# A change to a kernel

A Trainium2 kernel in raw Bass. Each change is traced through the code before it is run; then its result is given, and at the end why.

## The inputs

From the reference program:

~~~python
kernel_name = 'mk_seq_postln_d1_jaxref_r4_80ed1f'
_drawn_inputs = setup_inputs
def setup_inputs(seed: int=0):
    np.random.seed(seed)
    _w = jnp.asarray
    def _L0_attn_setup():
        import jax, jax.numpy as jnp
        import numpy as np
        N_HEADS = 16
        WINDOW = 128
        EPS = 1e-06
        NEG_INF = -1e+30
        def _l2norm(t):
            n = jnp.sqrt(jnp.sum(t * t, axis=-1, keepdims=True))
            return t / jnp.maximum(n, EPS)
        key = jax.random.key(seed)
        ks = jax.random.split(key, 5)
        B, T, D = (2, 512, 256)
        scale = 1.0 / np.sqrt(D)
        return {'x': jax.random.normal(ks[0], (B, T, D), dtype=jnp.float32), 'Wq': jax.random.normal(ks[1], (D, D), dtype=jnp.float32) * scale, 'Wk': jax.random.normal(ks[2], (D, D), dtype=jnp.float32) * scale, 'Wv': jax.random.normal(ks[3], (D, D), dtype=jnp.float32) * scale, 'Wo': jax.random.normal(ks[4], (D, D), dtype=jnp.float32) * scale}
    _L0_attn_in = _L0_attn_setup()
    def _L0_ffn_setup():
        import jax, jax.numpy as jnp
        import numpy as np
        def _binarize(w):
            alpha = jax.lax.stop_gradient(jnp.mean(jnp.abs(w), axis=1, keepdims=True))
            bw = alpha * jnp.sign(w)
            return w + jax.lax.stop_gradient(bw - w)
        key = jax.random.key(seed)
        k1, k2, k3, k4, k5 = jax.random.split(key, 5)
        D, H = (256, 1024)
        x = jax.random.normal(k1, (64, 196, D), dtype=jnp.float32)
        w1 = jax.random.normal(k2, (H, D), dtype=jnp.float32) * 0.02
        b1 = jax.random.normal(k3, (H,), dtype=jnp.float32) * 0.02
        w2 = jax.random.normal(k4, (D, H), dtype=jnp.float32) * 0.02
        b2 = jax.random.normal(k5, (D,), dtype=jnp.float32) * 0.02
        return {'x': x, 'w1': w1, 'b1': b1, 'w2': w2, 'b2': b2}
    _L0_ffn_in = _L0_ffn_setup()
    _d = {'L0_attn_x': _L0_attn_in['x'], 'L0_attn_Wq': _L0_attn_in['Wq'], 'L0_attn_Wk': _L0_attn_in['Wk'], 'L0_attn_Wv': _L0_attn_in['Wv'], 'L0_attn_Wo': _L0_attn_in['Wo'], 'L0_ffn_w1': _L0_ffn_in['w1'], 'L0_ffn_b1': _L0_ffn_in['b1'], 'L0_ffn_w2': _L0_ffn_in['w2'], 'L0_ffn_b2': _L0_ffn_in['b2']}
    _x0 = _d['L0_attn_x']
    _d['L0_attn_x'] = jax.random.normal(jax.random.fold_in(jax.random.key(seed), 1), (1, 4096, 256), dtype=_x0.dtype)
    del _x0
    return _d
def setup_inputs(seed=0):
    import zlib
    import numpy as np
    out = dict(_drawn_inputs(seed))
    spreads = {}
    factors = {'L0_ffn_b1': 8.0, 'L0_ffn_b2': 2.923}
    for name, (base, spread) in spreads.items():
        noise = np.random.default_rng([zlib.crc32(name.encode()), seed]).standard_normal(out[name].shape)
        drawn = base * np.exp(spread * noise) if base else spread * noise
        out[name] = jnp.asarray(drawn.astype(out[name].dtype))
    for name, factor in factors.items():
        out[name] = (out[name] * factor).astype(out[name].dtype)
    return out
~~~

## The kernel

This version passes the check below. Parts that the changes do not touch are left out, as marked.

~~~python
import math
from contextlib import ExitStack
import numpy as np
import concourse.bass as bass
from concourse import mybir
F32 = mybir.dt.float32
F16 = mybir.dt.float16
I32 = mybir.dt.int32
ALU = mybir.AluOpType
ACT = mybir.ActivationFunctionType
AX = mybir.AxisListType
P = 128
D = 256
DC = D // P
T = 4096
NB = T // P
H = 16
HD = D // H
XS = 4
CH = 4
NC = H // CH
HID = 1024
# ... lines 23 to 29 stand in the diff
QK_SCALE = 2.0 ** 10
FADE_ZERO = 72
SLOPES = [2.0 ** (-8.0 * h / (H - 1)) for h in range(H)]
# ... lines 33 to 56 left out
    before = HIDDEN_BANKS + HIDDEN_BANKS[:at]
    return next(n for n in range(1, len(before) + 1) if before[-n] == HIDDEN_BANKS[at])
def count(sem_engine, sem, value):
    if isinstance(value, int) and value <= 0:
        return
    sem_engine.wait_ge(sem, value)
# ... lines 63 to 66 left out
def build(nc, x, xT, wqkvT, woT, w1, w1T, b1c, w2T, b2, out):
    with ExitStack() as ctx:
        def sb(name, shape, dt=F32):
            return ctx.enter_context(nc.sbuf_tensor(name, shape, dt))
        def sem(name):
            return ctx.enter_context(nc.semaphore(name))
        wqkv = sb("wqkv", [P, DC, 3 * D])
        wo = sb("wo", [P, DC, D])
        w1_nat = sb("w1_nat", [P, HC, D])
# ... lines 76 to 95 left out
        resid = sb("resid", [P, NB, D])
# ... lines 97 to 103 left out
        qkn = sb("qkn", [P, 2, 2 * D])
        parts = sb("parts", [P, 2, 2 * H, 4, HD], F16)
# ... lines 106 to 112 left out
        mv = sb("mv", [P, 2])
        yparts = sb("yparts", [P, 2, 2, DC, GB, P], F16)
        yT = sb("yT", [P, 2, 2, DC, GB, P], F16)
        mv_late = sb("mv_late", [P, LATE, 2])
        late_rstd, zvar, power = sb("late_rstd", [P, LATE]), sb("zvar", [P, LATE]), sb("power", [P, LATE])
# ... lines 118 to 141 left out
        def in_psum(i, next3):
            return next3 and (not isinstance(i, int) or i >= 0)
        def root_parts(i, next3):
            return parts_in_psum if in_psum(i, next3) else (half[:], nt_a[:], nt_b[:])
        ZBANKS, LAST_ZBANKS = (0, 1, 0, 1), (0, 1, 2, 3)
        LAST_HALVES = 3, 4
        turned_at, bound_at, mean_at = ps[0:1, VO, D:D + P], ps[:, VO, D + P:D + P + 1], ps[:, VO, 0:D]
        x_in = [sem(f"x_in_{n}") for n in range(XS)]
        wqk_in = [sem(f"wqk_in_{k}") for k in range(DC)]
# ... lines 151 to 157 stand in the diff
        fade_made = sem("fade_made")
        qkproj_done, sq_done, ss_done, newton, qkn_done = (
            sem(n) for n in ("qkproj_done", "sq_done", "ss_done", "newton", "qkn_done"))
        first_high, first_low = sem("first_high"), sem("first_low")
        hi_done, lo_done, parts_ready = sem("hi_done"), sem("lo_done"), sem("parts_ready")
        qk_in = [sem("qk_in_even"), sem("qk_in_odd")]
        v_done, v_ready = sem("v_done"), sem("v_ready")
        s_done, exp_done, cut_ready = sem("s_done"), sem("exp_done"), sem("cut_ready")
        pv_done, sums_turned = sem("pv_done"), sem("sums_turned")
        rden_done, onorm_done = sem("rden_done"), sem("onorm_done")
        ot_ready, wo_done = sem("ot_ready"), sem("wo_done")
        resid_done, stats_done, aggr_done, ln_seed = (
            sem(n) for n in ("resid_done", "stats_done", "aggr_done", "ln_seed"))
        prep, w2_summed = sem("prep"), sem("w2_summed")
        sgn_ready, bias_ready, means_done = sem("sgn_ready"), sem("bias_ready"), sem("means_done")
        own_cut = sem("own_cut")
        abs_done = sem("abs_done")
        bound_done, bound_turned, bound_max_done, bound_all = (
            sem(n) for n in ("bound_done", "bound_turned", "bound_max_done", "bound_all"))
# ... lines 177 to 183 stand in the diff
        zrooted, z_ready = sem("zrooted"), sem("z_ready")
        end_rooted, end_root = sem("end_rooted"), sem("end_root")
        zlast_sum, rows_by_act, last_row = sem("zlast_sum"), sem("rows_by_act"), sem("last_row")
        stored = [sem("stored_even"), sem("stored_odd")]
        block = ctx.enter_context(nc.Block())
        @block.sync
        def _(sp):
            def load_block(n, slot):
                count(sp, v_done, n - XS + 1)
                sp.dma_start(xt[:, slot], xT[n]).then_inc(x_in[slot], 16)
                sp.dma_start(resid[:, n, :], x[n]).then_inc(x_in[slot], 16)
            def turn_parts(n, s):
                scored, doubled = (n - 2) * NC, n + 1
                if not isinstance(n, int):
# ... lines 198 to 205 stand in the diff
            for n in range(DC):
                sp.dma_start(wqkv[:, n, 0:2 * D], wqkvT[:, n, 0:2 * D]).then_inc(wqk_in[n], 16)
                sp.dma_start(xt[:, n], xT[n]).then_inc(x_in[n], 16)
            for n in range(DC, XS):
                sp.dma_start(xt[:, n], xT[n]).then_inc(x_in[n], 16)
            sp.dma_start(wqkv[:, :, 2 * D:3 * D], wqkvT[:, :, 2 * D:3 * D]).then_inc(wv_in, 16)
            sp.dma_start(w2_t, w2T).then_inc(w2_in, 16)
# ... lines 213 to 219 left out
            sp.dma_start(wo[:], woT).then_inc(wo_in, 16)
            load_block(XS + 3, 3)
            for n in range(2):
                sp.dma_start(resid[:, n, :], x[n]).then_inc(first_resid[0], 16)
            turn_parts(XS, 0)
            for n in range(2, XS):
                sp.dma_start(resid[:, n, :], x[n]).then_inc(first_resid[1], 16)
# ... lines 227 to 230 left out
            with sp.Fori(0, NB // XS - 5) as t:
# ... lines 232 to 234 left out
            for dst, src in ((bias1, b1c), (bias2, b2)):
                sp.dma_start(dst[:], src).then_inc(bias_in, 16)
            for s in range(XS):
                cols = slice(s * HID // XS, s * HID // XS + HID // XS)
                turn_parts(NB - 3 * XS + s, s)
                load_block(NB - 2 * XS + s, s)
                sp.dma_start(w1_t[:, :, cols], w1T[:, :, cols]).then_inc(w1t_in, 16)
            for s in range(XS):
# ... lines 243 to 249 stand in the diff
                    low, used = sp.to_reg(low), sp.to_reg(used)
                sp.wait_ge(wv_in, 16)
                sp.wait_ge(ylo_done, low)
                count(sp, h_done, used if not isinstance(n, int) or n > 1 else 0)
                sp.dma_start_transpose(yT[:, par].rearrange("p a k b t -> p (a k b) t"),
# ... lines 255 to 260 left out
            def store_group(g, par):
                sp.wait_ge(z_ready, g * GB + GB)
                sp.dma_start(out[g], resid_group[:, g]).then_inc(stored[par], 16)
# ... lines 264 to 270 left out
            sp.wait_ge(z_ready, (NG - 3) * GB + 2)
            sp.wait_ge(rows_by_act, 2)
            sp.dma_start(out[NG - 3], resid_group[:, NG - 3]).then_inc(stored[1], 16)
            sp.wait_ge(rows_by_act, 2 + GB)
            sp.dma_start(out[NG - 2], resid_group[:, NG - 2]).then_inc(stored[0], 16)
            sp.wait_ge(rows_by_act, 2 + GB + 2)
            sp.dma_start(out[NG - 1, :, 0:2, :], resid_group[:, NG - 1, 0:2, :]).then_inc(stored[1], 16)
            sp.wait_ge(last_row, 2)
            sp.dma_start(out[NG - 1, :, 2:4, :], resid_group[:, NG - 1, 2:4, :]).then_inc(stored[1], 16)
            for par in range(2):
                sp.wait_ge(stored[par], 16 * NG // 2 + 16 * par)
        @block.tensor
        def _(pe):
            def scores(i, c, par, slot, both):
# ... lines 285 to 294 left out
                for t in range(2):
                    for hp in range(2):
                        row = slice(64 * hp, 64 * hp + 64)
                        queries = qkT[row, 2 * c + t]
                        for half, (first, last) in enumerate(windows):
                            keys = slice(P // 2 * half, P // 2 * half + P // 2)
                            if both and slot == 0:
                                first, last, moving = 0, 2 * P, queries[:, XS - 1::1 - XS, :]
# ... lines 303 to 361 left out
            def step(i, slot, out=True, pv=True, next1=True, next3=True, both=True, early=False,
                     amid=None, before_values=None, behind=None):
                par = slot % 2
                scores(i, 0, par, slot, both)
                scores(i, 1, par, slot, both)
                if amid:
                    amid()
                if next3:
                    project_qk(i + 3, (slot + 3) % XS)
                if out:
                    project_out(i - 4, par)
                if before_values:
                    before_values()
                if next1 and not early:
                    project_v(i + 1, (slot + 1) % XS)
                scores(i, 2, par, slot, both)
                scores(i, 3, par, slot, both)
                if early:
                    project_v(i + 1, (slot + 1) % XS)
                if behind:
                    behind()
                if pv:
                    for c in range(NC):
                        weighted_sum(i - 2, c, (slot - 2) % XS)
# ... lines 386 to 418 left out
            def hidden(n, k, par):
# ... lines 420 to 428 left out
                elif isinstance(n, int) and n == 1:
                    used = FIRST_BANKS + HIDDEN_BANKS[HC:HC + k]
# ... lines 431 to 434 left out
                else:
                    pe.wait_ge(hlo_done, n * HC + k - bank_age(par * HC + k) + 1)
                if k == 0:
                    pe.wait_ge(y_in[par], (n - par) * 8 + 16)
                for m, (a, c) in enumerate((a, c) for a in range(2) for c in range(DC)):
                    mm = nc.tensor.matmul(ps[:, bank, :], sgn1[:, c, P * k:P * k + P], yT[:, par, a, c, :, :],
                                          start=(m == 0), stop=(m == 2 * DC - 1))
# ... lines 442 to 448 stand in the diff
                    count(pe, zscaled, g * GB + b - 1)
                if isinstance(g, int) and g == 0:
                    if b == 0:
# ... lines 452 to 455 left out
                for m, (a, k) in enumerate((a, k) for a in range(2) for k in range(HC)):
                    if b == 0 and a == 0:
                        pe.wait_ge(hhi_done, high_count(g, k))
                    if b == 0 and a == 1:
                        pe.wait_ge(hlo_done, g * HC + k + 1)
                    mm = nc.tensor.matmul(ps[:, banks[b], 0:D], hid[par][:, a, k, P * b:P * b + P], sgn2[:, k, :],
                                          start=(m == 0), stop=(m == 2 * HC - 1))
# ... lines 463 to 531 left out
        def _(act):
# ... lines 533 to 541 left out
            def high_halves(n, par, first=False):
                act.wait_ge(qkn_done, n + 1)
                count(act, qk_in[par], 8 * (n - 2 - par) + 16 if not isinstance(n, int) or n >= 2 else 0)
                src = qkn[:, par, :].rearrange("p (h d) -> p h d", d=HD)
# ... lines 546 to 551 left out
            def double(n, par):
                done = n + 1
                if not isinstance(n, int):
                    done = act.to_reg(done)
                act.wait_ge(lo_done, done)
                nc.scalar.activation(parts[:, par, 0:H, 2:4, :], parts[:, par, 0:H, 0:2, :],
                                     ACT.Copy).then_inc(parts_ready, 1)
            def step(i, slot, next2=True, next3=True, ln=True, both=True, norm=True, high_first=False,
                     squares_first=False, doubled=True, before_rows=None, amid=None, tail=None):
                par = slot % 2
                own, near = OWN_AT[slot], NEAR_AT[par]
                at = slice(near, own + 1, own - near)
                def exps(c):
                    act.wait_ge(s_done, i * NC + c + 1)
                    if c == 0:
                        count(act, pv_done, i - 2)
                    banks = ps[:, SC + 2 * (c % 2):SC + 2 * (c % 2) + 2, :]
                    if both:
                        to = prob[:, at, CH * c:CH * c + CH, :].rearrange("p s h q -> p h s q")
                        scored = banks.rearrange("p b (t s q) -> p (b t) s q", t=2, s=2)
                    else:
                        to = prob[:, own, CH * c:CH * c + CH, :]
                        scored = banks.rearrange("p b (t q) -> p (b t) q", t=2)[:, :, P:2 * P]
                    nc.scalar.activation(to, scored, ACT.Exp, scale=QK_SCALE ** -2).then_inc(exp_done, 1)
                if high_first:
                    high_halves(i + 2, par)
                exps(0)
                exps(1)
                if next2 and not high_first and not squares_first:
                    high_halves(i + 2, par)
                if next3:
                    squares(i + 3, 1 - par)
                if before_rows:
                    before_rows()
                if squares_first:
                    high_halves(i + 2, par)
                if amid:
                    amid()
                exps(2)
                exps(3)
                if norm and (next3 or ln):
                    norm_of(i, next3, ln)
                if next2 and doubled:
                    double(i + 2, par)
                if tail:
                    tail()
            def norm_of(i, next3, ln):
                base, cols = norm_base(i, next3), norm_columns(next3, ln)
# ... lines 600 to 602 left out
            def signs2(quarter):
                rows = slice(quarter * HC // GB, quarter * HC // GB + HC // GB)
                act.wait_ge(w2_in, 16)
                nc.scalar.activation(sgn2[:, rows, :], w2_t[:, rows, :], ACT.Sign).then_inc(sgn_ready, 1)
            def signs1(quarter):
                cols = slice(quarter * HID // GB, quarter * HID // GB + HID // GB)
                act.wait_ge(w1t_in, 16 * XS)
                nc.scalar.activation(sgn1[:, :, cols], w1_t[:, :, cols], ACT.Sign).then_inc(sgn_ready, 1)
# ... lines 611 to 616 left out
            high_halves(0, 0, first=True)
            norm_of(-2, True, False)
            squares(2, 0)
            high_halves(1, 1, first=True)
            norm_of(-1, True, False)
            signs2(0)
            signs2(1)
            step(0, 0, ln=False, both=False, high_first=True, doubled=False)
# ... lines 625 to 633 stand in the diff
                nc.scalar.activation(yparts[:, par, 0, :, b, :], resid4[:, n * GB + b, :, :], ACT.Copy).then_inc(yhi_done, 1)
            def gelu_of(n, k, par):
                act.wait_ge(h_done, n * HC + k + 1)
# ... lines 637 to 639 left out
            def high_hidden(n, k, par):
                act.wait_ge(gelu_done, n * HC + k + 1)
                nc.scalar.activation(hid[par][:, 0, k, :], ps[:, hidden_bank(n, k, par), :], ACT.Copy,
                                     scale=h_scale[:]).then_inc(hhi_done, 1)
            def activate(n, par, nxt=True):
                if not isinstance(n, int) or n > 1:
                    act.wait_ge(ffn2_done, n * GB - GB)
                for b in range(GB):
                    pair = (2 * b, 2 * b + 1)
                    if nxt and b == 0:
                        high_y(n + 1, 0, 1 - par)
                        high_y(n + 1, 1, 1 - par)
# ... lines 652 to 655 left out
                    if nxt and b == 0:
                        high_y(n + 1, 2, 1 - par)
                        high_y(n + 1, 3, 1 - par)
            def high_pair():
                high_y(1, 2, 1)
                high_y(1, 3, 1)
            def middle_signs():
                signs1(2)
                signs1(3)
# ... lines 665 to 685 stand in the diff
                gelu_of(0, k, 0)
                high_hidden(0, k, 0)
            activate(1, 1)
            with act.Fori(0, (NG - 4) // 2) as t:
                for par in range(2):
                    activate(t * 2 + 2 + par, par)
            activate(NG - 2, 0)
            activate(NG - 1, 1, nxt=False)
            def end_rows(n, rows, shifts, scales):
                act.wait_ge(end_root, n + 1)
                for b, m in enumerate(rows):
                    nc.scalar.activation(resid[:, m, :], resid[:, m, :], ACT.Identity, bias=shifts[:, b:b + 1],
                                         scale=scales[:, b:b + 1]).then_inc(rows_by_act, 1)
            sixth, first = slice(0, GB), slice(GB, GB + 2)
# ... lines 700 to 703 left out
        def _(dve):
            def rsqrt_seed(s, half_, eps, op, done, scale=1.0):
                nc.vector.tensor_scalar(half_, s, eps, -0.5 / scale ** 2, op, ALU.mult).then_inc(done, 1)
            def rsqrt_round(half_, a, b, y, done, base):
                dve.wait_ge(done, base + 3)
                nc.vector.tensor_tensor(a, half_, y, ALU.mult).then_inc(done, 1)
                dve.wait_ge(done, base + 4)
                nc.vector.tensor_tensor(b, a, y, ALU.mult).then_inc(done, 1)
                dve.wait_ge(done, base + 5)
                nc.vector.scalar_tensor_tensor(out=y, in0=b, scalar=1.5, in1=y, op0=ALU.add,
                                               op1=ALU.mult).then_inc(done, 1)
# ... lines 715 to 718 left out
            def scale_sums(q, par):
                to = late_rden if isinstance(q, int) and q >= NB - 3 else rden_in_psum
                dve.wait_ge(sums_turned, q + 1)
                nc.vector.reciprocal(to, turned[:, :, HD]).then_inc(rden_done, 1)
                dve.wait_ge(rden_done, q + 1)
                count(dve, ot_ready, q)
                nc.vector.tensor_tensor(otok[:].rearrange("p b a d -> p a b d"),
# ... lines 726 to 728 left out
                                        ALU.mult).then_inc(onorm_done, 1)
# ... lines 730 to 736 left out
            def add_output(q, par=0, late=False):
# ... lines 738 to 741 left out
                nc.vector.tensor_tensor(resid[:, q, :], resid[:, q, :], added, ALU.add).then_inc(resid_done, 1)
            def row_stats(n, to):
                dve.wait_ge(consts, 2)
                dve.wait_ge(resid_done, n + 1)
                count(dve, aggr_done, n)
                nc.vector.bn_stats(stats[:], resid[:, n, :]).then_inc(stats_done, 1)
                dve.wait_ge(consts, 2)
                dve.wait_ge(stats_done, n + 1)
                count(dve, y_done, n if to is mv else 0)
                nc.vector.bn_aggr(to[:], stats[:]).then_inc(aggr_done, 1)
            def double(n, par):
                dve.wait_ge(lo_done, n + 1)
                nc.vector.tensor_copy(parts[:, par, 0:H, 2:4, :],
# ... lines 755 to 765 stand in the diff
                v = ps[:, VO, 0:D].rearrange("p (h d) -> p h d", d=HD)
                nc.vector.tensor_tensor(faded[:, :, slot, :, 0:HD], v.unsqueeze(1).to_broadcast([P, 2, H, HD]),
                                        fade[:].unsqueeze(3).to_broadcast([P, 2, H, HD]), ALU.mult).then_inc(v_ready, 1)
            def sums_of(n):
# ... lines 770 to 772 left out
                nc.vector.tensor_reduce(ss[:], sq[:].rearrange("p (h d) -> p h d", d=HD), AX.X, ALU.add).then_inc(ss_done, 1)
            def seeds_of(n, ln):
                to = root_parts(n - 3, True)[0]
                if ln:
                    dve.wait_ge(aggr_done, n - 6)
                    rsqrt_seed(mv[:, 1:2], to[:, 2 * H:2 * H + 1], LN_EPS, ALU.add, ln_seed, Y_SCALE)
# ... lines 779 to 783 left out
            def round_of(i, next3, ln):
                cols = norm_columns(next3, ln)
                rsqrt_round(*(part[:, cols] for part in root_parts(i, next3)), rnorm[:, cols], newton, norm_base(i, next3))
            def normalise_rows(n, par):
                dve.wait_ge(newton, norm_base(n - 3, True) + NORM_OPS)
                count(dve, lo_done, n - 1)
                nc.vector.tensor_tensor(qkn[:, par, :].rearrange("p (h d) -> p h d", d=HD),
                                        ps[:, QK[par], :].rearrange("p (h d) -> p h d", d=HD),
                                        rnorm[:, 0:2 * H].unsqueeze(2).to_broadcast([P, 2 * H, HD]),
                                        ALU.mult).then_inc(qkn_done, 1)
            def y_row(n, next3):
                dve.wait_ge(consts, 2)
# ... lines 796 to 802 stand in the diff
                    round_of(i - 1, True, prev_ln)
                    normalise_rows(i + 2, par)
                scale_sums(i - 3, 1 - par)
                add_output(i - 4, par)
                if next1 and not next3:
# ... lines 808 to 815 stand in the diff
                    seeds_of(i + 3, ln)
            nc.vector.memset(mean_ones[:], 1.0 / HID).then_inc(layout, 1)
            nc.vector.memset(eps[:], LN_EPS * Y_SCALE ** 2)
# ... lines 819 to 832 left out
            for n in range(2):
                nc.vector.tensor_scalar(fade_parts[:, n, :, :], slope_of[:], positions[:, n:n + 1], None,
                                        ALU.mult).then_inc(layout, 1)
            dve.wait_ge(fade_made, 1)
            nc.vector.tensor_tensor(fade[:], fade_parts[:, :, 0, :], fade_parts[:, :, 1, :], ALU.mult).then_inc(fade_made, 1)
            dve.wait_ge(fade_made, 2)
            for at in range(2):
                made = nc.vector.tensor_copy(faded[:, at, :, :, HD], fade[:, at, :].unsqueeze(1).to_broadcast([P, XS, H]))
            made.then_inc(consts, 1)
            def abs_w2(first, last):
                cols = slice(first, last)
# ... lines 844 to 852 stand in the diff
                dve.wait_ge(bound_turned, 1)
                nc.vector.tensor_reduce(bound_max[:], turned_at, AX.X, ALU.max).then_inc(bound_max_done, 1)
            sums_of(0)
# ... lines 856 to 860 left out
            split_keys(0)
            round_of(-2, True, False)
            normalise_rows(1, 1)
            dve.wait_ge(first_low, 1)
# ... lines 865 to 869 left out
            dve.wait_ge(first_low, 2)
# ... lines 871 to 891 left out
            sums_of(6)
            fade_values(4, 0)
            seeds_of(6, False)
# ... lines 895 to 950 stand in the diff
            take_bound()
            add_output(NB - 5, 1)
            scale_bound()
            hidden_scales()
            second_scale()
            late_stats(NB - 5)
            def hidden_low(n, k, par):
                bank = ps[:, hidden_bank(n, k, par), :]
                dve.wait_ge(hhi_done, high_count(n, k))
                nc.vector.scalar_tensor_tensor(out=hid[par][:, 1, k, :], in0=bank, scalar=h_scale[:],
                                               in1=hid[par][:, 0, k, :], op0=ALU.mult,
                                               op1=ALU.subtract).then_inc(hlo_done, 1)
            def scale_out(g, b, banks=ZBANKS):
# ... lines 964 to 967 left out
                nc.vector.tensor_tensor(z[:, b, :], ps[:, banks[b], 0:D], alpha2[:], ALU.mult).then_inc(zscaled, 1)
            def statistics(g, b, par, stat=None):
# ... lines 970 to 972 left out
                if b == 0:
                    count(dve, z_ready, g * GB - GB - (2 if isinstance(g, int) and g == NG - 1 else 0))
                dve.wait_ge(zsum, m + 1)
                count(dve, zaggr, m)
                nc.vector.bn_stats(zstats[:], resid[:, m, :]).then_inc(zstat, 1)
# ... lines 978 to 980 left out
            def normalise(g, b, par):
                m = g * GB + b
                rooted = g + 1
                dve.wait_ge(consts, 2)
# ... lines 985 to 1004 stand in the diff
                    if last:
                        hidden_low(g + 1, 2 * b, 1 - par)
                    scale_out(g, b)
                    for k in (2 * b + 1,) if last else (2 * b, 2 * b + 1):
# ... lines 1009 to 1029 stand in the diff
                                               op1=ALU.mult).then_inc(end_root, 1)
            def last_half(n):
                cols = slice(P * n, P * n + P)
                dve.wait_ge(ffn2_done, NB + n)
                dve.wait_ge(zsum, NB - GB)
                nc.vector.tensor_tensor(z[:, GB - 1, cols], ps[:, LAST_HALVES[n], 0:P], alpha2[:, cols],
                                        ALU.mult).then_inc(zscaled, 1)
                dve.wait_ge(zscaled, NB + n)
                dve.wait_ge(yb_done, NB)
                nc.vector.tensor_tensor(resid[:, NB - 1, cols], z[:, GB - 1, cols], resid[:, NB - 1, cols],
                                        ALU.add).then_inc(zlast_sum, 1)
                dve.wait_ge(consts, 2)
                dve.wait_ge(zlast_sum, n + 1)
                nc.vector.bn_stats(last_stats[:, n, :], resid[:, NB - 1, cols]).then_inc(zstat, 1)
            def finish_last():
                g = NG - 1
                sixth, first = slice(0, GB), slice(GB, GB + 2)
# ... lines 1047 to 1063 left out
                for b in (2, 3):
                    m = NB - GB + b
                    nc.vector.tensor_scalar(resid[:, m, :], resid[:, m, :], zmv[:, 1, b, 0:1], rnorm[:, GB + b:GB + b + 1],
                                            ALU.subtract, ALU.mult).then_inc(last_row, 1)
# ... lines 1068 to 1095 left out
        def _(pool):
# ... lines 1097 to 1118 left out
                    own.then_inc(cut_ready, 1)
            def low_halves(n, par):
                split = pool.to_reg(n + 1)
# ... lines 1122 to 1129 stand in the diff
            def step(i, slot, next2=True, both=True, low_at=1, behind=None):
                for pair in range(NC // 2):
                    if next2 and pair == low_at:
                        low_halves(i + 2, slot % 2)
                    cut_pair(i, pair, slot, both)
                if behind:
                    behind()
            for n in range(2):
                pool.wait_ge(first_high, n + 1)
                nc.gpsimd.tensor_tensor(parts[:, n, 0:H, 1, :], qkn[:, n, 0:D].rearrange("p (h d) -> p h d", d=HD),
                                        parts[:, n, 0:H, 0, :], ALU.subtract).then_inc(lo_done, 1)
            step(0, 0, both=False, low_at=0)
            step(1, 1, low_at=0)
# ... lines 1143 to 1147 left out
            def low_y(n, b, par):
# ... lines 1149 to 1152 left out
                nc.gpsimd.tensor_tensor(yparts[:, par, 1, :, b, :], resid4[:, m, :, :], yparts[:, par, 0, :, b, :],
                                        ALU.subtract).then_inc(ylo_done, 1)
            def add_b2(n, b):
# ... lines 1156 to 1159 left out
                nc.gpsimd.tensor_tensor(resid[:, m, :], resid[:, m, :], bias2[:], ALU.add).then_inc(yb_done, 1)
            def add_residual(g, b):
# ... lines 1162 to 1166 left out
                nc.gpsimd.tensor_tensor(resid[:, m, :], z[:, b, :], resid[:, m, :], ALU.add).then_inc(zsum, 1)
            def root(g, par):
                summed = g * GB + GB
                pool.wait_ge(id_zero, 2)
# ... lines 1171 to 1188 stand in the diff
                    for b in range(GB):
                        low_y(g + 2, b, par)
# ... lines 1191 to 1199 stand in the diff
            step(NB - 11, 1, low_at=0, behind=lambda: low_y(0, 0, 0))
            step(NB - 10, 2, low_at=0, behind=lambda: low_y(0, 1, 0))
            step(NB - 9, 3, low_at=0, behind=lambda: low_y(0, 2, 0))
            step(NB - 8, 0, low_at=0, behind=lambda: low_y(0, 3, 0))
            for n in range(1, 4):
                step(NB - 8 + n, n, low_at=0)
            step(NB - 4, 0, low_at=0)
            step(NB - 3, 1, low_at=0)
            step(NB - 2, 2, next2=False)
# ... lines 1209 to 1213 left out
            pool.wait_ge(bias_in, 16 * 2)
            nc.gpsimd.tensor_scalar(bias2[:], bias2[:], Y_SCALE, 1.0, ALU.mult, ALU.mult).then_inc(bias_ready, 1)
            pool.wait_ge(bias_ready, 1)
# ... lines 1217 to 1222 stand in the diff
                for par in range(2):
                    group_step(t * 2 + 2 + par, par)
            group_step(NG - 2, 0, nxt2=False)
            end_root_of(0, NB - GB, zmv[:, 0, :, 1], slice(0, GB))
            for b in range(GB - 1):
                add_residual(NG - 1, b)
            end_root_of(1, NB - 2, zmv[:, 1, 0:2, 1], slice(GB, GB + 2))
            end_root_of(2, NB, zmv[:, 1, 2:4, 1], slice(GB + 2, 2 * GB))
# ... lines 1231 to 1257 left out
~~~

## The check

Each version is built for the chip and then run in the instruction-level simulator with its race detector on. The run must end, and the outputs must be finite and agree with the reference within bounds. A version can fail by a data race, a semaphore race, a deadlock, NaN or inf, wrong values, a read of memory that it has not written, or a refusal by the build. The simulator fills memory that was never written with NaN and refuses most reads of bytes that still belong to an earlier tile. The race detector takes semaphore waits and drains, with what follows from them, as order. Queue order serves between TensorE's matmuls and transposes, except in the row-tile case below; on another engine it does not order a compute instruction's write after an earlier compute instruction's read, whatever the distance. It also counts as data races, when nothing orders them, two engines on one PSUM bank and 32-partition quadrant, reads included; two matmuls from different row tiles of one tiling mode into one bank and quadrant; and two Pool instructions in which different Q7 cores both read or both write the same 16 partitions, the cores being counted from each operand's start partition. A wait on an engine's compute instruction covers its earlier compute instructions. Most reads of SBUF or PSUM bytes last written under another tensor's name are refused, padding included.

## Change 1, to the kernel above

~~~diff
--- before.py
+++ after.py
@@ -23,7 +23,7 @@
 HC = HID // P
 GB = 4
 NG = NB // GB
-LATE = 8
+LATE = 20
 Y_SCALE = 2.0 ** 11
 NORM_EPS = 1e-6
 LN_EPS = 1e-5
@@ -151,7 +151,7 @@
         wv_in, wo_in = sem("wv_in"), sem("wo_in")
         first_resid = [sem("first_resid_pair"), sem("second_resid_pair")]
         w2_in, w1t_in, bias_in = sem("w2_in"), sem("w1t_in"), sem("bias_in")
-        w1_in = sem("w1_in")
+        w1_in = [sem(f"w1_in_{n}") for n in range(XS)]
         consts = sem("consts")
         id_zero, idx_made, layout = sem("id_zero"), sem("idx_made"), sem("layout")
         id_made = sem("id_made")
@@ -177,7 +177,7 @@
         y_done, yhi_done, ylo_done, yb_done = (sem(n) for n in ("y_done", "yhi_done", "ylo_done", "yb_done"))
         y_in = [sem("y_in_even"), sem("y_in_odd")]
         late_rooted = sem("late_rooted")
-        padded = sem("padded")
+        padded, late_padded = sem("padded"), sem("late_padded")
         h_done, gelu_done, hhi_done, hlo_done = (sem(n) for n in ("h_done", "gelu_done", "hhi_done", "hlo_done"))
         ffn2_done = sem("ffn2_done")
         zscaled, zsum, zstat, zaggr = (sem(n) for n in ("zscaled", "zsum", "zstat", "zaggr"))
@@ -198,8 +198,8 @@
                     scored, doubled = sp.to_reg(scored), sp.to_reg(doubled)
                 sp.wait_ge(wv_in, 16)
                 count(sp, s_done, scored)
-                if isinstance(n, int) and n < 2:
-                    sp.wait_ge(first_low, n + 1)
+                if isinstance(n, int) and (n < 2 or n == NB - 1):
+                    sp.wait_ge(first_low, n + 1 if n < 2 else 2 + 1)
                 sp.wait_ge(parts_ready, doubled)
                 sp.dma_start_transpose(qkT[:, :, s, :],
                                        parts[:, s % 2].rearrange("p h a d -> p (h a d)")).then_inc(qk_in[s % 2], 16)
@@ -243,7 +243,7 @@
                 rows = slice(s * HC // XS, s * HC // XS + HC // XS)
                 turn_parts(NB - 2 * XS + s, s)
                 load_block(NB - XS + s, s)
-                sp.dma_start(w1_nat[:, rows, :], w1[:, rows, :]).then_inc(w1_in, 16)
+                sp.dma_start(w1_nat[:, rows, :], w1[:, rows, :]).then_inc(w1_in[s], 16)
             def turn_y(n, par):
                 low, used = n * GB + GB, n * HC - HC
                 if not isinstance(n, int):
@@ -442,7 +442,7 @@
                 mm.then_inc(h_done, 1)
             def means():
                 pe.wait_ge(w2_summed, 3)
-                pe.wait_ge(abs_done, 6)
+                pe.wait_ge(abs_done, 8)
                 nc.tensor.matmul(mean_at, mean_ones[:], w2_sum[:], start=True, stop=True).then_inc(means_done, 1)
             def second(g, b, par, banks=ZBANKS):
                 if b < 2 or banks is ZBANKS:
@@ -625,9 +625,11 @@
             step(1, 1, ln=False, squares_first=True)
             step(2, 2, ln=False, squares_first=True)
             step(3, 3, ln=False, squares_first=True)
-            with act.Fori(0, (NB - 16) // XS) as t:
+            with act.Fori(0, (NB - LATE) // XS) as t:
                 for n in range(XS):
                     step(t * XS + 4 + n, n)
+            for n in range(XS):
+                step(NB - LATE + 4 + n, n, ln=False)
             def high_y(n, b, par):
                 act.wait_ge(y_done, n * GB + b + 1)
                 count(act, y_in[par], (n - par) * 8)
@@ -665,21 +667,21 @@
             def last_signs():
                 signs2(2)
                 signs2(3)
-            step(NB - 12, 0, tail=lambda: high_y(0, 0, 0))
-            step(NB - 11, 1, tail=lambda: high_y(0, 1, 0))
-            step(NB - 10, 2, tail=lambda: high_y(0, 2, 0))
-            step(NB - 9, 3, tail=lambda: high_y(0, 3, 0))
+            step(NB - 12, 0, ln=False, tail=lambda: high_y(0, 0, 0))
+            step(NB - 11, 1, ln=False, tail=lambda: high_y(0, 1, 0))
+            step(NB - 10, 2, ln=False, tail=lambda: high_y(0, 2, 0))
+            step(NB - 9, 3, ln=False, tail=lambda: high_y(0, 3, 0))
             for n in range(4):
-                step(NB - 8 + n, n)
+                step(NB - 8 + n, n, ln=False)
             step(NB - 4, 0, ln=False, amid=lambda: signs1(0))
-            step(NB - 3, 1, next3=False, ln=False, amid=lambda: signs1(1), tail=lambda: high_y(1, 0, 1))
+            step(NB - 3, 1, next3=False, ln=False, doubled=False, amid=lambda: signs1(1), tail=lambda: high_y(1, 0, 1))
             step(NB - 2, 2, next2=False, next3=False, ln=False, amid=middle_signs, tail=lambda: high_y(1, 1, 1))
             step(NB - 1, 3, next2=False, next3=False, ln=False, amid=last_signs, tail=high_pair)
             nc.scalar.preload_act_table_set("gelu_and_others")
-            act.wait_ge(abs_done, 5)
+            act.wait_ge(abs_done, 7)
             gelu_of(0, 0, 0)
             gelu_of(0, 1, 0)
-            act.wait_ge(abs_done, 8)
+            act.wait_ge(abs_done, 10)
             high_hidden(0, 0, 0)
             high_hidden(0, 1, 0)
             for k in range(2, HC):
@@ -755,11 +757,12 @@
                                       parts[:, par, 0:H, 0:2, :]).then_inc(parts_ready, 1)
             def split_keys(n):
                 dve.wait_ge(hi_done, n + 1)
-                nc.vector.tensor_tensor(parts[:, n, H:2 * H, 2:4, :],
-                                        qkn[:, n, D:2 * D].rearrange("p (h d) -> p h d", d=HD).unsqueeze(2).to_broadcast(
+                par = n % 2
+                nc.vector.tensor_tensor(parts[:, par, H:2 * H, 2:4, :],
+                                        qkn[:, par, D:2 * D].rearrange("p (h d) -> p h d", d=HD).unsqueeze(2).to_broadcast(
                                             [P, H, 2, HD]),
-                                        parts[:, n, H:2 * H, 0:2, :], ALU.subtract).then_inc(first_low, 1)
-                double(n, n)
+                                        parts[:, par, H:2 * H, 0:2, :], ALU.subtract).then_inc(first_low, 1)
+                double(n, par)
             def fade_values(n, slot):
                 dve.wait_ge(v_done, n + 1)
                 count(dve, pv_done, n - 3)
@@ -796,7 +799,7 @@
                 dve.wait_ge(newton, norm_base(n + 4, next3) + NORM_OPS)
                 nc.vector.tensor_scalar(resid[:, n, :], resid[:, n, :], mv[:, 0:1],
                                         rnorm[:, 2 * H:2 * H + 1], ALU.subtract, ALU.mult).then_inc(y_done, 1)
-            def step(i, slot, prev_ln=True, prev3=True, next1=True, next3=True, ln=True):
+            def step(i, slot, prev_ln=True, prev3=True, next1=True, next3=True, ln=True, late=False):
                 par = slot % 2
                 turn_sums(i - 3)
                 if prev3:
@@ -808,8 +811,7 @@
                     fade_values(i + 1, (slot + 1) % XS)
                 if prev_ln:
                     y_row(i - 5, prev3)
-                late_row_of = i - 4 - (NB - LATE) if isinstance(i, int) else -1
-                row_stats(i - 4, mv if late_row_of < 0 else mv_late[:, late_row_of, :])
+                row_stats(i - 4, mv_late[:, i - 4 - (NB - LATE), :] if late else mv)
                 if next3:
                     sums_of(i + 3)
                     fade_values(i + 1, (slot + 1) % XS)
@@ -844,9 +846,9 @@
                 dve.wait_ge(w2_in, 16)
                 nc.vector.tensor_reduce(w2_sum[:, cols], w2_t[:, :, cols].rearrange("p k d -> p d k"), AX.X, ALU.add,
                                         apply_absolute_value=True).then_inc(w2_summed, 1)
-            def abs_w1(first, last):
-                rows = slice(first, last)
-                dve.wait_ge(w1_in, 16 * XS)
+            def abs_w1(quarter):
+                rows = slice(quarter * HC // XS, quarter * HC // XS + HC // XS)
+                dve.wait_ge(w1_in[quarter], 16)
                 nc.vector.tensor_reduce(alpha1[:, rows], w1_nat[:, rows, :], AX.X, ALU.add,
                                         apply_absolute_value=True).then_inc(abs_done, 1)
             def take_bound():
@@ -895,56 +897,60 @@
             abs_w2(P + P // 2, D)
             step(4, 0, prev_ln=False)
             dve.wait_ge(first_resid[1], 16 * 2)
-            with dve.Fori(0, (NB - 12) // XS) as t:
+            with dve.Fori(0, 2) as t:
                 for n in range(XS):
                     step(t * XS + 5 + n, (n + 1) % XS)
+            for n in range(XS - 1):
+                step(NB - LATE + 1 + n, (n + 1) % XS)
+            step(NB - LATE + 4, 0, ln=False, late=True)
+            for n in range(2 * XS):
+                step(NB - LATE + 5 + n, (n + 1) % XS, prev_ln=False, ln=False, late=True)
             def size_of_bias():
                 dve.wait_ge(bias_in, 16 * 2)
                 nc.vector.scalar_tensor_tensor(out=abs_bias[:], in0=bias1[:], scalar=-1.0, in1=bias1[:], op0=ALU.mult,
                                                op1=ALU.max).then_inc(abs_done, 1)
             def bound_rows():
-                dve.wait_ge(abs_done, 3)
+                dve.wait_ge(abs_done, 5)
                 nc.vector.tensor_tensor(bound[:], abs_bias[:], alpha1[:], ALU.add).then_inc(abs_done, 1)
-                dve.wait_ge(abs_done, 4)
+                dve.wait_ge(abs_done, 6)
                 nc.vector.tensor_reduce(bound1[:], bound[:], AX.X, ALU.max).then_inc(bound_done, 1)
                 nc.vector.tensor_scalar(alpha1[:], alpha1[:], 1.0 / (D * Y_SCALE), None, ALU.mult).then_inc(abs_done, 1)
             def scale_bound():
                 dve.wait_ge(bound_all, 1)
                 nc.vector.tensor_scalar(bound1[:], bound_at, 1e-30 / HID, HID * 2.0 ** -14, ALU.max, ALU.mult).then_inc(abs_done, 1)
             def hidden_scales():
-                dve.wait_ge(abs_done, 6)
+                dve.wait_ge(abs_done, 8)
                 nc.vector.reciprocal(h_scale[:], bound1[:]).then_inc(abs_done, 1)
-                dve.wait_ge(abs_done, 7)
+                dve.wait_ge(abs_done, 9)
                 nc.vector.tensor_scalar(h_scale[:].bitcast(I32), h_scale[:].bitcast(I32), 0x7F800000, None,
                                         ALU.bitwise_and).then_inc(abs_done, 1)
-                dve.wait_ge(abs_done, 8)
+                dve.wait_ge(abs_done, 10)
                 nc.vector.tensor_scalar(h_unscale[:].bitcast(I32), h_scale[:].bitcast(I32), -1.0, float(254 << 23),
                                         ALU.mult, ALU.add).then_inc(abs_done, 1)
             def second_scale():
                 dve.wait_ge(means_done, 1)
-                dve.wait_ge(abs_done, 9)
+                dve.wait_ge(abs_done, 11)
                 nc.vector.tensor_scalar(alpha2[:], mean_at, h_unscale[:], Y_SCALE, ALU.mult, ALU.mult).then_inc(prep, 1)
             def late_stats(n):
                 row_stats(n, mv_late[:, n - NB + LATE, :])
-            for n in range(3):
-                step(NB - 7 + n, n + 1)
-            step(NB - 4, 0, ln=False)
+            for n in range(4):
+                step(NB - 7 + n, (n + 1) % XS, prev_ln=False, ln=False, late=True)
+                abs_w1(n)
+            size_of_bias()
+            bound_rows()
             turn_sums(NB - 6)
             dve.wait_ge(newton, norm_base(NB - 4, True) + 3)
             scale_sums(NB - 6, 0)
             round_of(NB - 4, True, False)
             normalise_rows(NB - 1, 1)
-            size_of_bias()
             add_output(NB - 7, 1)
+            late_stats(NB - 7)
             fade_values(NB - 2, 2)
-            late_stats(NB - 7)
-            abs_w1(0, HC // 2)
+            split_keys(NB - 1)
             turn_sums(NB - 5)
             scale_sums(NB - 5, 1)
             add_output(NB - 6, 0)
             fade_values(NB - 1, 3)
-            abs_w1(HC // 2, HC)
-            bound_rows()
             late_stats(NB - 6)
             turn_sums(NB - 4)
             scale_sums(NB - 4, 0)
@@ -985,20 +991,20 @@
                 dve.wait_ge(zrooted, rooted)
                 nc.vector.tensor_scalar(resid[:, m, :], resid[:, m, :], zmv[:, par, b, 0:1], zrstd[:, par, b:b + 1],
                                         ALU.subtract, ALU.mult).then_inc(z_ready, 1)
-            def late_row(b):
+            def late_row(m):
                 dve.wait_ge(consts, 2)
-                dve.wait_ge(late_rooted, 1)
-                nc.vector.tensor_scalar(resid[:, NB - LATE + b, :], resid[:, NB - LATE + b, :], mv_late[:, b, 0:1],
-                                        late_rstd[:, b:b + 1], ALU.subtract, ALU.mult).then_inc(y_done, 1)
+                dve.wait_ge(late_rooted, m // GB - (NB - LATE) // GB + 1)
+                nc.vector.tensor_scalar(resid[:, m, :], resid[:, m, :], mv_late[:, m - NB + LATE, 0:1],
+                                        late_rstd[:, m - NB + LATE:m - NB + LATE + 1],
+                                        ALU.subtract, ALU.mult).then_inc(y_done, 1)
             def finish_first():
                 for b in range(GB):
                     scale_out(0, b)
                     for k in (2 * b, 2 * b + 1):
                         hidden_low(1, k, 1)
                     if b > 0:
-                        late_row(b - 1)
-                    if b > 0:
                         statistics(0, b - 1, 0)
+                    late_row(NB - LATE + b)
             def finish_group(g, par):
                 for b in range(GB):
                     last = isinstance(g, int) and g == NG - 2 and b == GB - 1
@@ -1009,21 +1015,19 @@
                         hidden_low(g + 1, k, 1 - par)
                     if b == 0:
                         statistics(g - 1, GB - 1, 1 - par)
-                        if g == 1:
-                            late_row(3)
                     elif b == 1:
                         if isinstance(g, int) and g == NG - 2:
                             dve.wait_ge(zrooted, NG - 2)
                             nc.vector.scalar_tensor_tensor(out=fifth_shift[:], in0=zmv[:, 1, 2:4, 0], scalar=-1.0,
                                                            in1=zrstd[:, 1, 2:4], op0=ALU.mult,
                                                            op1=ALU.mult).then_inc(end_root, 1)
-                        if g <= LATE - 4:
-                            late_row(g + 3)
                     elif b == 2 or not isinstance(g, int) or g < NG - 2:
                         normalise(g - 1, 2 * b - 4, 1 - par)
                         normalise(g - 1, 2 * b - 3, 1 - par)
                     if b > 0:
                         statistics(g, b - 1, par)
+                    if g + 3 < NG:
+                        late_row((g + 3) * GB + b)
             def end_shift(n, mean, cols):
                 dve.wait_ge(end_rooted, n + 1)
                 nc.vector.scalar_tensor_tensor(out=shift[:, cols], in0=mean, scalar=-1.0, in1=rnorm[:, cols], op0=ALU.mult,
@@ -1122,8 +1126,11 @@
                 pool.wait_ge(id_zero, 2)
                 pool.wait_ge(hi_done, split)
                 src = qkn[:, par, :].rearrange("p (h d) -> p h d", d=HD)
-                nc.gpsimd.tensor_tensor(parts[:, par, 0:H, 1, :], src[:, 0:H, :], parts[:, par, 0:H, 0, :],
-                                        ALU.subtract)
+                queries = nc.gpsimd.tensor_tensor(parts[:, par, 0:H, 1, :], src[:, 0:H, :], parts[:, par, 0:H, 0, :],
+                                                  ALU.subtract)
+                if isinstance(n, int) and n == NB - 1:
+                    queries.then_inc(lo_done, 1)
+                    return
                 nc.gpsimd.tensor_tensor(parts[:, par, H:2 * H, 2:4, :],
                                         src[:, H:2 * H, :].unsqueeze(2).to_broadcast([P, H, 2, HD]),
                                         parts[:, par, H:2 * H, 0:2, :], ALU.subtract).then_inc(lo_done, 1)
@@ -1171,18 +1178,20 @@
                 pool.wait_ge(zaggr, summed)
                 nc.gpsimd.tensor_tensor(zvar[:, 0:GB], zmv[:, par, :, 1], pad[:, 0:GB], ALU.add).then_inc(padded, 1)
                 pool.wait_ge(id_zero, 2)
-                pool.wait_ge(padded, g + 2)
+                pool.wait_ge(padded, g + 1)
                 nc.gpsimd.tensor_tensor(zrstd[:, par, :], zvar[:, 0:GB], power[:, 0:GB], ALU.pow).then_inc(zrooted, 1)
-            def late_root():
-                pool.wait_ge(aggr_done, NB)
-                nc.gpsimd.tensor_scalar(zvar[:], mv_late[:, :, 1], LN_EPS, Y_SCALE ** -2, ALU.add, ALU.mult).then_inc(padded, 1)
-                pool.wait_ge(padded, 1)
-                nc.gpsimd.tensor_tensor(late_rstd[:], zvar[:], power[:], ALU.pow).then_inc(late_rooted, 1)
+            def late_root(g):
+                cols = slice(g * GB - NB + LATE, g * GB - NB + LATE + GB)
+                pool.wait_ge(aggr_done, g * GB + GB)
+                nc.gpsimd.tensor_scalar(zvar[:, cols], mv_late[:, cols, 1], LN_EPS, Y_SCALE ** -2, ALU.add,
+                                        ALU.mult).then_inc(late_padded, 1)
+                pool.wait_ge(late_padded, g - (NB - LATE) // GB + 1)
+                nc.gpsimd.tensor_tensor(late_rstd[:, cols], zvar[:, cols], power[:, 0:GB], ALU.pow).then_inc(late_rooted, 1)
             def end_root_of(n, summed, var, cols):
                 blocks = cols.stop - cols.start
                 pool.wait_ge(zaggr, summed)
                 nc.gpsimd.tensor_tensor(zvar[:, 0:blocks], var, pad[:, 0:blocks], ALU.add).then_inc(padded, 1)
-                pool.wait_ge(padded, NG + n)
+                pool.wait_ge(padded, NG - 1 + n)
                 nc.gpsimd.tensor_tensor(rnorm[:, cols], zvar[:, 0:blocks], power[:, 0:blocks], ALU.pow).then_inc(end_rooted, 1)
             def group_step(g, par, nxt2=True):
                 if nxt2:
@@ -1191,9 +1200,7 @@
                 for b in range(GB):
                     add_residual(g, b)
                     if b == 0:
-                        if isinstance(g, int) and g == 0:
-                            late_root()
-                        else:
+                        if not isinstance(g, int) or g > 0:
                             root(g - 1, 1 - par)
                     if nxt2:
                         add_b2(g + 2, b)
@@ -1217,6 +1224,8 @@
             for n in range(2):
                 for b in range(GB):
                     add_b2(n, b)
+            for g in range((NB - LATE) // GB, NG):
+                late_root(g)
             group_step(0, 0)
             group_step(1, 1)
             with pool.Fori(0, (NG - 4) // 2) as t:
~~~

### Trace

1. The hunks, in order.
- `LATE` 8 to 20: `mv_late`, `late_rstd`, `zvar`, `power`.
- `w1_in` becomes four semaphores; `late_padded` is new.
- SP: `turn_parts(31)` also waits `first_low` 3; each `w1_nat` quarter signals `w1_in[s]`.
- PE: `means` waits `abs_done` 8.
- ACT: the loop becomes `(NB - LATE) // XS` trips, then `ln=False` steps; step 29 gets `doubled=False`; the `abs_done` waits become 7 and 10.
- DVE: `split_keys` uses `par`; `step` takes `late`; `abs_w1` goes by quarter; the steps are regrouped; `split_keys(NB - 1)` is added; `late_row(m)` moves.
- Pool: `low_halves(31)` does queries only; `late_root(g)` goes per group; the `padded` counts change.

2. DVE step numbers. `step(4, 0)` comes first. `dve.Fori(0, 2)` gives 5..12, `range(XS - 1)` gives 13, 14, 15, then 16, then `NB - LATE + 5 + n` gives 17..24, then `NB - 7 + n` gives 25..28. Slots: 13 to 1, 15 to 3, 16 to 0, 17 to 1, 24 to 0, 25 to 1, 28 to 0. Nothing is skipped. `y_row(i - 5)` last runs at step 16 for row 11. `row_stats(i - 4, ...)` fills `mv_late` index 0 at step 16 (row 12), index 12 at step 28 (row 24). `late_stats(25)` is index 13 and row 31 is index 19, the last of 20.

3. Does ACT agree about LN columns? Its loop has 12 // 4 = 3 trips, steps 4..15 with `ln`. Steps 16..19 follow with `ln=False`, then 20..28 the same. DVE seeds LN at steps 4..15; step 16 rounds with `prev_ln=True` for 15, step 17 with `prev_ln=False` for 16. Both engines agree at each step. The body of `norm_of` is left out.

4. Does dropping `y_row` and its `y_done` wait remove needed DVE self-order in steps 17..28? `row_stats` still waits `resid_done, n + 1`, which covers earlier DVE work up to `add_output`, and `count(dve, aggr_done, n)` protects `stats`. The wait on `y_done` protected only `mv`, and it is skipped because `to` is a slice of `mv_late`, each slice written once. `normalise_rows` still waits `newton` through `NORM_OPS`, which covers the rounds. No reader of `mv` remains after row 11.

5. `abs_done` by count: four `abs_w1` make 4, `size_of_bias` 5, the add into `bound` 6, `alpha1` scaling 7, `scale_bound` 8, reciprocal 9, mask 10, unscale 11. Waits: 5 before the add, 6 before the in-place `alpha1` write, 7 before GELU, 8 in `means` and `hidden_scales`, then 9, 10, 11; high hidden waits 10. All match.

6. Can `abs_w1(3)` block for ever? It follows DVE step 28 and waits `w1_in[3]`. SP first issues `turn_parts(27)` (`parts_ready` 28, `s_done` 100) and `load_block(31)` (`v_done` 28, the value projection of block 27, PE step 26). DVE step 28 already consumed `v_done` 30. The earlier quarters need less. Each semaphore has one DMA, so 16 means landed, as the Trainium skill's DMA page requires. `bias_in` is issued before these. No cycle.

7. The new key split for block 31. DVE waits `hi_done` 32; ACT signals it in step 29 after `exps(0)` and `exps(1)`. Is ACT waiting on DVE there? Those exps need scores 29 and `pv_done` 27; DVE itself has already passed `scale_sums(26)`, `add_output(25)` and `fade_values(30)`, which need PE in the middle of step 29. `high_halves(31)` needs `qkn_done` 32 from `normalise_rows(NB - 1, 1)`, issued before the split. `double(31, 1)` waits `lo_done` 32, from Pool's queries alone, which need only `hi_done` 32 and step 28 cuts. It closes.

8. Are the bytes of `parts[:, 1]` free? The transposing DMA of block 29 reads them. ACT waits `qk_in[1]` at 8*(31-2-1)+16 = 240 = 15 transposes, and block 29 is the fifteenth odd one. `hi_done` 32 carries that order to DVE and Pool. DVE writes key columns 2:4, Pool query column 1: disjoint. `double` reads query 0:2 after both, and `turn_parts(31)` waits `first_low` 3 and `parts_ready` 32. Operands and dtypes are those of the two earlier splits.

9. Is `parts_ready` now a semaphore race? ACT doubles 2..30, DVE doubles 31. The wait for 31 (block 30) could be met by DVE's increment if ACT's double(30) were pending. Double(30) is in ACT step 28, ahead of the `high_halves(31)` whose `hi_done` DVE awaited; the check says that such a wait covers the engine's earlier instructions. So DVE's increment follows ACT's. Likewise `lo_done` has Pool as sole producer: 32 increments for 32 blocks, since the early `return` still signals.

10. Late roots. For g = 3..7, `cols` = 0:4 .. 16:20, `aggr_done` waits 16..32, `late_padded` waits 1..5. `power[:, 0:GB]` matches four columns. `late_row(m)` waits m//4 - 3 + 1: 1 for rows 12..15, 5 for rows 28..31. That wait also orders the in-place write after `bn_stats` of the same row, through `aggr_done`.

11. `zvar` reuse: `root(0)` writes columns 0:4 which the pow of `late_root(3)` read. Queue order does not serve on Pool. `root(0)` waits `zaggr` 4; DVE produces that after `late_row(12)` waited `late_rooted` 1, the increment of exactly that pow. Closed. `padded` now counts roots alone: `root(g)` waits g + 1, six roots 0..5 precede, and `end_root_of(0)` waits NG - 1 = 7.

12. Pool now blocks on `aggr_done` 32 before `group_step(0)`. Could DVE need `group_step(0)` first? The old late row came at b = 1 of `finish_first` and needed all 32 statistics, so they stand before `finish_first`. Until then DVE needs hidden group 0, whose y parts Pool lowered in steps 21..24. The calls of `late_stats` for 28..31 and of `low_y(1, ...)` are left out. No printed cycle.

13. Late rows against consumers. `finish_first` writes 12..15; `finish_group(g)` writes (g+3)*4+b for g = 1..4, giving 16..31; g = 5 fails `g + 3 < NG`. `y_done` stays in row order after 12. ACT needs rows 12..15 in `activate(2)`, which also waits `ffn2_done` 4; `finish_first` needs hidden lows of group 1 from `activate(1)`, and zsum 3 from Pool, whose `low_y(2, b)` needs only `activate(1)` too. Middle trip: `activate(3)` needs rows 16..19 from `finish_group(1)`, which needs `activate(2)` and Pool's `low_y(3)`, also fed by `activate(2)`. Last: `activate(6)` needs 28..31 from `finish_group(4)`, which needs `activate(5)`. The chain always steps backwards. The calls of `finish_group` are left out; the old test `g <= LATE - 4` already required a decidable g.

14. Space: 12 more columns in three fp32 tiles and 24 in `mv_late` add 240 bytes per partition. The total cannot be formed, and growth is small. Four extra semaphores.

15. Weighing: no printed line gives a fault. The riskiest new access is DVE's share in `parts` for block 31 with its `parts_ready` increment; `dve.wait_ge(hi_done, n + 1)` closes both the overwrite and the counting question. What remains is in the left-out bodies. The forecast is that the version passes.

Verdict before the run: it passes the check (chance of passing: 86 in 100).

### Result

The version passed the check.

## Why change 1 passed

A near version deadlocked:

~~~text
DeadlockException: Deadlock detected!
simulate(): machine quiescent with 16 timeline(s) still parked — deadlock:
  Core 0: SP waits for PE, PE waits for DVE, DVE waits for SP.
  The program has branches, so an instruction said to be still to come may never run.
  Core 0: SP is stuck at I-288 (DMACopy, kernel.py:193): v_done (Sem132) is 27 and must be >= 28. PE I-1411 (Matmult, kernel.py:344) would add 1, but comes 4 instructions after I-1405, where PE is stuck; 4 more instructions would add to it.
[cut]
~~~

From that version to this one:

~~~diff
--- before.py
+++ after.py
@@ -152,5 +152,5 @@
         first_resid = [sem("first_resid_pair"), sem("second_resid_pair")]
         w2_in, w1t_in, bias_in = sem("w2_in"), sem("w1t_in"), sem("bias_in")
-        w1_in = sem("w1_in")
+        w1_in = [sem(f"w1_in_{n}") for n in range(XS)]
         consts = sem("consts")
         id_zero, idx_made, layout = sem("id_zero"), sem("idx_made"), sem("layout")
@@ -244,5 +244,5 @@
                 turn_parts(NB - 2 * XS + s, s)
                 load_block(NB - XS + s, s)
-                sp.dma_start(w1_nat[:, rows, :], w1[:, rows, :]).then_inc(w1_in, 16)
+                sp.dma_start(w1_nat[:, rows, :], w1[:, rows, :]).then_inc(w1_in[s], 16)
             def turn_y(n, par):
                 low, used = n * GB + GB, n * HC - HC
@@ -847,7 +847,7 @@
                 nc.vector.tensor_reduce(w2_sum[:, cols], w2_t[:, :, cols].rearrange("p k d -> p d k"), AX.X, ALU.add,
                                         apply_absolute_value=True).then_inc(w2_summed, 1)
-            def abs_w1(first, last):
-                rows = slice(first, last)
-                dve.wait_ge(w1_in, 16 * XS)
+            def abs_w1(quarter):
+                rows = slice(quarter * HC // XS, quarter * HC // XS + HC // XS)
+                dve.wait_ge(w1_in[quarter], 16)
                 nc.vector.tensor_reduce(alpha1[:, rows], w1_nat[:, rows, :], AX.X, ALU.add,
                                         apply_absolute_value=True).then_inc(abs_done, 1)
@@ -904,7 +904,6 @@
                 step(NB - LATE + 1 + n, (n + 1) % XS)
             step(NB - LATE + 4, 0, ln=False, late=True)
-            with dve.Fori(0, 2) as t:
-                for n in range(XS):
-                    step(t * XS + NB - LATE + 5 + n, (n + 1) % XS, prev_ln=False, ln=False, late=True)
+            for n in range(2 * XS):
+                step(NB - LATE + 5 + n, (n + 1) % XS, prev_ln=False, ln=False, late=True)
             def size_of_bias():
                 dve.wait_ge(bias_in, 16 * 2)
@@ -937,5 +936,5 @@
             for n in range(4):
                 step(NB - 7 + n, (n + 1) % XS, prev_ln=False, ln=False, late=True)
-                abs_w1(n * HC // 4, n * HC // 4 + HC // 4)
+                abs_w1(n)
             size_of_bias()
             bound_rows()
~~~

The easiest place to break was the DVE wait inside the steps that still feed PE. `abs_w1(n)` now follows DVE step 25 + n.

SP loads quarter s only after `load_block(NB - XS + s, s)`, whose `count(sp, v_done, n - XS + 1)` asks `v_done` 25, 26, 27, 28 for s = 0..3.

The near version waited `dve.wait_ge(w1_in, 16 * XS)` in the first call, after step 25. That needs all four quarters, so `v_done` 28. Step 25 itself had consumed only `v_done` 27, in `fade_values(26)`. The message matches: `v_done` "is 27 and must be >= 28", SP waits for PE, PE for DVE, DVE for SP. Value 28 comes from `project_v(27)` in PE step 26. Which DVE result PE lacked is cut; likely one of DVE step 26.

With `dve.wait_ge(w1_in[quarter], 16)`, quarter n needs `v_done` 25 + n, while `fade_values(26 + n)` has already seen 27 + n. SP's `turn_parts` ahead of it needs `s_done` 88 + 4n and `parts_ready` 25 + n, also behind DVE.

The rule, from the code and the message, is that a wait must not need work that comes after it in its own queue. One semaphore per load also makes 16 mean landed (the Trainium skill's DMA page).

On a chip. No chip run of this version is shown, and a pass in the simulator leaves that open.

The trace in hindsight. The forecast was right. Step 6 decided it: its figures for the last quarter (`parts_ready` 28, `s_done` 100, `v_done` 28 against 30 consumed) recount correctly. "The earlier quarters need less" is true but was not compared with DVE's earlier position, where the near version stuck; quarter 0 needs 25 against 27.

Step 9 is false in "ACT doubles 2..30": `step(0, 0, ln=False, both=False, high_first=True, doubled=False)` skips block 2, so ACT doubles 3..30. Block 2's doubling stands in left-out lines, likely on DVE. The argument about 30 and 31 is unaffected.

The pass settles, for the simulator, the doubts in steps 3, 12 and 13, which rested partly on left-out bodies and calls, and the unformed space total of step 14.

To carry over. When a bulk-load wait is moved up into an engine's pipelined steps, compute for the first call, not just the last, which progress the loading queue needs and whether that progress lies behind the waiting instruction; here one semaphore per quarter kept it so.
